# A change to a kernel

A Trainium2 kernel in raw Bass. Each change is traced through the code before it is run; then its result is given, and at the end why.

## The inputs

From the reference program:

~~~python
kernel_name = 'mk_decoder_postln_d1_seqx_r4_542f23'
~~~

The reference program's inputs, by name, type and shape:

~~~text
x: float32 [8, 512, 256]
ctx_1024: float32 [8, 512, 256]
L0_attn_Wqkv: float32 [256, 768]
L0_attn_Wout: float32 [256, 256]
L0_xattn_w_q: float32 [256, 256]
L0_xattn_b_q: float32 [256]
L0_xattn_w_k: float32 [256, 256]
L0_xattn_b_k: float32 [256]
L0_xattn_w_v: float32 [256, 256]
L0_xattn_b_v: float32 [256]
L0_xattn_w_o: float32 [256, 256]
L0_xattn_b_o: float32 [256]
L0_ffn_gate_w: float32 [8, 256]
L0_ffn_we_gate: float32 [8, 256, 256]
L0_ffn_we_up: float32 [8, 256, 256]
L0_ffn_we_down: float32 [8, 256, 256]
L0_ffn_ws_gate: float32 [512, 256]
L0_ffn_ws_up: float32 [512, 256]
L0_ffn_ws_down: float32 [256, 512]
~~~

## The kernel

This version passes the check below. Parts that the changes do not touch are left out, as marked.

~~~python
import concourse.bass as bass
from concourse import mybir
from contextlib import ExitStack
from dataclasses import dataclass, field
import numpy as np
F32 = mybir.dt.float32
F32R = mybir.dt.float32r
ALU = mybir.AluOpType
ACT = mybir.ActivationFunctionType
AX = mybir.AxisListType
P = 128
B, T, D = 8, 512, 256
H, HD = 16, 16
TT = T // P
FC = D // P
HG = 4
NG = H // HG
HM = H // FC
NSC, RING = 3, 4
# ... lines 20 to 25 left out
NMAX = H * TT
# ... lines 27 to 33 left out
FIRST, SECOND = 0, 1
SELF, CROSS = 0, 1
LAG = 2
TASKS = {
# ... lines 38 to 80 left out
AHEAD = 3
GATE = B + 3
# ... lines 83 to 90 left out
SPLIT = ("q", "k", "ck", "cq", "xt", "nt0", "nt1", "nm0", "nm1", "x", "c")
def exists(b):
    return not isinstance(b, int) or 0 <= b < B
def shifted(table, k):
    return {s: [(kind, n, k + off) for kind, n, off in table[s] if exists(k + off)] for s in table}
@dataclass
class Half:
# ... lines 98 to 122 left out
    def ring_users(self):
        users = []
        for s in range(STEPS):
            turn = self.maxima(s)
# ... lines 127 to 133 left out
    def owners(self):
# ... lines 135 to 148 left out
    return kind in PER and kind not in ("x", "c")
def job_at(kind):
    return NM_AT if kind in ("nm0", "nm1") else JOB_AT
# ... lines 152 to 158 left out
        before = (CROSS, b - 3) if exists(b - 3) else (SELF, b - 1)
    else:
        before = (SELF, b + LAG) if exists(b + LAG) else (CROSS, b - 1)
# ... lines 162 to 168 left out
def first(k, before=None):
# ... lines 170 to 173 left out
def second(k, before=None):
# ... lines 175 to 193 left out
def behind_loop():
# ... lines 195 to 204 left out
    post = Half("post", shifted(TASKS[FIRST], B + 2), last, None, None, c7, c6, c7, result={14: B - 1})
    return [seventh, fifth, sixth, last, post]
def upto(kind, b, n):
    return b * PER[kind] + n + 1
def upto_x1b(b):
    return b * (TT + 1) + TT
def wait_alone(eng, s, value, met, least):
    value = value if isinstance(value, int) else eng.snap(eng.to_reg(value))
    eng.wait_ge(met, least)
    eng.wait_ge(s, value)
# ... lines 215 to 222 stand in the diff
            return ctx.enter_context(nc.sbuf_tensor(name, shape, dt))
        def sem(name):
            return ctx.enter_context(nc.semaphore(name))
        stage = sb("stage", [P, FC, SLOTS, T], F32R)
        nf = sb("nf", [P, 2, FC, T], F32R)
        ot = sb("ot", [P, NG, T])
# ... lines 229 to 258 left out
        one = sb("one", [P, 1])
# ... lines 260 to 270 left out
        lo_done = {k: sem(f"{k}_lo") if k in ("q", "k", "x", "c") else read[k] for k in SPLIT}
# ... lines 272 to 276 left out
        smax_done, max_done, st_done, exp_done, pv_done, oev_done = (
# ... lines 278 to 311 left out
        def _(sp):
# ... lines 313 to 327 left out
            def stack(inst, before, g):
# ... lines 329 to 331 left out
                if before:
                    free = before[1] * NMAX + 4 * TT * (g + 1)
                    free = free if isinstance(free, int) else sp.snap(sp.to_reg(free))
# ... lines 335 to 432 left out
        def _(pool):
# ... lines 434 to 447 left out
            def split_lo(kind, b, n, out, value, high):
                pool.wait_ge(hi_done[kind], upto(kind, b, n))
                nc.gpsimd.tensor_tensor(out, value, high.bitcast(F32), ALU.subtract).then_inc(lo_done[kind], 1)
# ... lines 451 to 506 left out
        def _(act):
# ... lines 508 to 524 left out
            def split_hi(kind, b, n, out, value, bias=None):
                if kind in job_done and kind not in ("q", "k"):
                    act.wait_ge(job_done[kind], upto(kind, b, n))
                if bias is None:
                    ins = nc.scalar.activation(out, value, ACT.Copy)
                else:
                    ins = nc.scalar.activation(out, value, ACT.Identity, bias=bias)
                ins.then_inc(hi_done[kind], 1)
# ... lines 533 to 550 left out
            def task(kind, n, b, slot):
# ... lines 552 to 559 left out
                if kind in ("v", "cv"):
                    a = SELF if kind == "v" else CROSS
                    room = values_room((a, b))
                    held = b - 2 if isinstance(b, int) and room != 2 and values_room((a, b - 1)) == 2 else b - 1
# ... lines 564 to 620 left out
            def half(h):
                if h.name == "own0":
                    act.wait_ge(w_ready, 3)
                for s in range(STEPS):
                    if h.name == "second" and isinstance(h.k, int) and h.k == -1:
# ... lines 626 to 631 left out
                            share_of_stack(0)
                        if s == 7:
# ... lines 634 to 639 stand in the diff
                    for j in range(HG):
                        if j == NM_AT + 1:
                            for kind, n, b in h.table.get(s, []):
                                if kind in ("nm0", "nm1"):
                                    rows_hi(kind, n, b, h.slots[kind, n], h.cur, h.prv)
                        if h.cur:
# ... lines 646 to 652 left out
                            nc.scalar.activation(prob[:, s % 2, j, :], ps_sc[:, score_bank(h.cur, HG * s + j), :],
                                                 ACT.Exp, scale=HD ** -0.5).then_inc(exp_done[a], 1)
                    if s == 0 and h.tail:
                        head_outputs(h.tail, h.older, NG - 1)
# ... lines 657 to 664 stand in the diff
            def weights_lo(of, at):
                dve.wait_ge(w_hi, at)
                nc.vector.tensor_tensor(w[:, LO, :, of], staged_self[:, :, of], w[:, HI, :, of].bitcast(F32),
                                        ALU.subtract).then_inc(w_ready, 1)
            weights_lo(QK, 2)
            def split_lo(kind, b, n, out, high, value, bias=None):
                dve.wait_ge(hi_done[kind], upto(kind, b, n))
                if bias is None:
                    ins = nc.vector.tensor_tensor(out, value, high.bitcast(F32), ALU.subtract)
                else:
                    ins = nc.vector.scalar_tensor_tensor(out=out, in0=value, scalar=bias, in1=high.bitcast(F32),
                                                         op0=ALU.add, op1=ALU.subtract)
                ins.then_inc(read[kind], 1)
# ... lines 678 to 689 left out
            def task(kind, n, b, slot):
# ... lines 691 to 749 left out
                if kind in ("w0", "w1"):
# ... lines 751 to 763 left out
                    nc.vector.tensor_tensor(res[:, at, :], bank(slot).rearrange("p (t n) -> p t n", t=2),
                                            (x1c if a else xin)[:, at, :], ALU.add).then_inc(read[kind], 1)
# ... lines 766 to 771 left out
            def half(h):
                slots = h.slots
                for s in range(STEPS):
                    turn = h.maxima(s)
# ... lines 776 to 783 left out
                    for j in range(HG):
                        if j == NM_AT + 1:
                            for kind, n, b in h.table.get(s, []):
                                if kind in ("nm0", "nm1"):
                                    task(kind, n, b, slots[kind, n])
                        if turn:
# ... lines 790 to 795 stand in the diff
            pe.wait_ge(consts, 6)
            pe.wait_ge(w_hi, 1)
            def products(out, pairs):
                parts = [(a, b) for a, b in ((HI, HI), (HI, LO), (LO, HI))]
                for n, (l, r) in enumerate(pairs):
                    for k, (a, b) in enumerate(parts):
                        ins = nc.tensor.matmul(out, l(a), r(b), start=(n == 0 and k == 0),
                                               stop=(n == len(pairs) - 1 and k == len(parts) - 1))
                return ins
            def free(user):
                if user and user[0] == "max":
                    (a, b), n = user[1:]
                    pe.wait_ge(max_done[a], b * NMAX + n + 1)
                elif user:
                    kind, n, b = user
                    pe.wait_ge(read[kind], upto(kind, b, n))
# ... lines 812 to 823 left out
            def turn(n, slot, src):
                for t in range(TT):
                    ins = nc.tensor.transpose(bank(slot)[:, P * t:P * t + P], src[:, t, P * n:P * n + P], ident[:, :])
                return ins
# ... lines 828 to 870 left out
            def scores(inst, before, s, j):
                (a, b), g, c = inst, s // TT, s % TT
                h, n = HG * g + j, HG * s + j
                if n >= NSC:
                    pe.wait_ge(exp_done[a], b * NMAX + n - NSC + 1)
                elif before:
                    m = max(m for m in range(NMAX) if score_bank(before, m) == score_bank(inst, n))
                    pe.wait_ge(exp_done[before[0]], before[1] * NMAX + m + 1)
                if c == 0 and j == 0:
                    pe.wait_ge(mrow_in[a][g % 2], b * 128 + (g // 2) * 64 + 64)
                rows = slice(SIDE * (h % 2), SIDE * (h % 2) + NPROD + 2)
                nc.tensor.matmul(ps_sc[:, score_bank(inst, n), :], qk[rows, 1, h // 2, P * c:P * c + P], qk[rows, 0, h // 2, :],
                                 start=True, stop=True).then_inc(st_done[a], 1)
            def head_outputs(inst, before, s):
                (a, b), g, c = inst, s // TT, s % TT
                pe.wait_ge(exp_done[a], b * NMAX + HG * s + HG)
# ... lines 887 to 889 left out
                if c == 0:
                    if g:
                        pe.wait_ge(oev_done[a], b * NG + g)
                    elif before:
                        pe.wait_ge(oev_done[before[0]], before[1] * NG + NG)
                for j in range(HG):
                    ins = nc.tensor.matmul(ps_out[32 * j:32 * j + 32, :], va[:, values_room(inst), c, HG * g + j, :],
                                           prob[:, s % 2, j, :], start=(c == 0), stop=(c == TT - 1),
                                           tile_position=(0, 32 * j))
# ... lines 899 to 918 stand in the diff
                    pe.wait_ge(consts, 10)
                if h.name == "own2":
                    pe.wait_ge(consts, 11)
                owners, slots = (h.before.owners() if h.before else [None] * RING), h.slots
# ... lines 923 to 927 left out
                for s in range(STEPS):
                    turn = h.maxima(s)
                    for j in range(HG):
# ... lines 931 to 935 left out
                        if h.cur:
                            scores(h.cur, h.prv, s, j)
                        if turn:
                            inst, n = turn[j]
                            scores_max(inst, n, take(("max", inst, n), ("max", inst[0], n)))
                        for kind, n, b in h.table.get(s, []):
# ... lines 942 to 954 stand in the diff
EXPERTS = list(range(NE, NE + NSHARED)) + list(range(NE))
NX = len(EXPERTS)
I = 256
IC = I // P
CAP = -(-5 * B * T * 2 // (4 * NE))
PLACES = NE * CAP
CH = 256
CT = CH // P
NCH = CAP // CH
# ... lines 964 to 968 left out
ROUTE_STEPS = 29
SELECTED = 16
CHOSEN = 19
TOKENS = B * T
ROW_W, ROW_N = D, D + NE
ROW = D + 2 * NE
PICKS = 3
KEPT = NCH
HELD = 4
EARLY = 2
# ... lines 979 to 999 stand in the diff
        def sem(name):
            return ctx.enter_context(nc.semaphore(name))
        w1 = sb("we1", [P, 2, 3, FC, I], F32R)
        before = sb("before", [P, P], BF16)
# ... lines 1004 to 1009 left out
        sg = sb("sg", [P, 2, T])
        h = sb("h", [P, 2, T])
        hf = sb("hf", [P, 2, 2, IC, T], F32R)
        ym = sb("ym", [P, MARGIN, TT, D])
        st6 = sb("st62", [P, 2, TT, 6])
# ... lines 1015 to 1027 stand in the diff
        extra = sb("extra", [P, CT, 1])
        dest = sb("dest", [P, KEPT, CT], U32)
        ys = sb("ys", [P, NCH, CT, D])
# ... lines 1031 to 1034 left out
        ps_gu, ps_dn, ps_t = banks
        logits = ps_t[:, 1, 0:TT * NE].rearrange("p (t e) -> p t e", t=TT)
        counts = ps_t[:, 1, P:P + (TT + 1) * NE].rearrange("p (t e) -> p t e", e=NE)
        w_in = [sem("w_in0"), sem("w_in1")]
# ... lines 1039 to 1046 stand in the diff
        sums_out = [sem(f"sums_out{q}") for q in range(MARGIN)]
        scattered = [sem(f"scattered{q}") for q in range(HELD)]
        xs_in = [sem(f"xs_in{c}") for c in range(NCH)]
        picked = sem("picked")
        added = [sem(f"added{c}") for c in range(NCH)]
        even_in = [sem(f"even_in{s}") for s in range(3)]
        last_done, total_done, moments_done, rstd_done, norm_done = (
            sem("last_done"), sem("total_done"), sem("moments_done"), sem("rstd2d"), sem("norm_done"))
        out_done = sem("out_done")
        TURNS, NJ = (B - AHEAD) * FC, len(JOBS)
        PER_BLOCK = 16 * 2 * TT
        block = ctx.enter_context(nc.Block())
        def after(eng, s, value):
            if not (isinstance(value, int) and value <= 0):
                eng.wait_ge(s, value)
        def by_pairs(eng, count, body, unit=1):
# ... lines 1063 to 1101 left out
        def _(sp):
            def load_block(i):
                sp.dma_start(xin[:, i % HELD, :, 0:D], odd_rows[i]).then_inc(x_in[i % HELD], 16)
            def load_weights(n, expert):
                sp.dma_start(wraw[:, n % 2, :, :, :], w_moe[expert]).then_inc(w_in[n % 2], 16)
# ... lines 1107 to 1111 left out
            load_weights(2, EXPERTS[2])
            for i in range(B):
                if i + HELD < B:
                    sp.wait_ge(scattered[i % HELD], PER_BLOCK * (i // HELD + 1))
                    if i + HELD == B - 1:
                        sp.wait_ge(x2_out, B * 16)
# ... lines 1118 to 1132 stand in the diff
                    if is_chunk(g - 1):
                        wait_alone(sp, picked, PICKS * g, x_in[0], 16)
                        wait_alone(sp, xt_done, TURNS + g, x_in[0], 16)
                    load_chunk(g + NCH - 1, (j - 1) % NCH)
                e = 2 * kk + j // NCH
                if j % NCH == 3 and (not isinstance(e, int) or 1 <= e < NE - 3):
                    wait_alone(sp, w_lo, e + 2 + NSHARED, x_in[0], 16)
# ... lines 1140 to 1143 left out
            for c in range(NCH):
                sp.wait_ge(added[c], 16 * CT * (NE - 1))
            sp.wait_ge(dn_done, of_chunk(CHUNKS - NCH - 1))
            for n in range(6):
                load_even(n)
            for c in range(NCH):
                sp.wait_ge(added[c], 16 * CT * NE)
# ... lines 1151 to 1161 left out
        def _(pool):
# ... lines 1163 to 1183 left out
            def add(kk, j):
# ... lines 1185 to 1219 left out
            for pair in range(2):
# ... lines 1221 to 1224 left out
                nc.gpsimd.tensor_tensor(rstd[:, q, at, :], mv[:, q, at, 1:2], eps[:, at, :], ALU.add).then_inc(last_done, 1)
                nc.gpsimd.tensor_tensor(shift[:, q, at, :], mv[:, q, at, 0:1], mone[:, at, :], ALU.mult).then_inc(last_done, 1)
# ... lines 1227 to 1229 left out
                nc.gpsimd.tensor_tensor(shift[:, q, at, :], shift[:, q, at, :], rstd[:, q, at, :], ALU.mult).then_inc(last_done, 1)
        @block.scalar
        def _(act):
            def split_hi(at, par, loaded):
                act.wait_ge(w_in[par], 16 * (loaded - 1 + par))
                nc.scalar.activation(weights[at][:, HI, :, :, :].rearrange("p a f i -> p (a f i)"),
                                     wraw[:, par, :, :, :].rearrange("p a f i -> p (a f i)"),
                                     ACT.Copy).then_inc(w_hi, 1)
            def x_hi(i, f):
                act.wait_ge(xt_done, (i - AHEAD) * FC + f + 1)
                nc.scalar.activation(xf[:, i, HI, f, :], ps_t[:, 0, :], ACT.Copy).then_inc(xhi_done, 1)
            def table(function, i):
# ... lines 1242 to 1248 stand in the diff
                    act.wait_ge(h_done, of_chunk(CHUNKS - 2 + c))
                elif j:
                    act.wait_ge(h_done, of_job(j - 1, c))
                nc.scalar.activation(sg[:, c, :], ps_gu[:, 2 * c, :], ACT.Silu).then_inc(silu_done, 1)
            def h_hi(j, c):
                act.wait_ge(h_done, of_job(j, c))
                if c == 0:
                    if j in (LATE, LATE + 1):
                        act.wait_ge(dn_done, of_chunk(CHUNKS - 2 + j - LATE))
                    elif j >= 2:
                        act.wait_ge(dn_done, of_job(j - 2, 1))
                nc.scalar.activation(hf[:, j % 2, HI, c, :], h[:, c, :], ACT.Copy).then_inc(hhi_done, 1)
            def keep(j):
                for pair in range(2):
                    act.wait_ge(dn_done, of_job(j, pair))
                    if j >= B + MARGIN:
                        act.wait_ge(total_done, 2 * (j - MARGIN - B) + pair + 1)
                    if pair == 0 and MARGIN <= j < B + MARGIN:
                        act.wait_ge(sums_out[j % MARGIN], 16 * (j // MARGIN))
                    nc.scalar.activation(ym[:, j % MARGIN, 2 * pair:2 * pair + 2, :].rearrange("p t d -> p (t d)"),
                                         ps_dn[:, pair, :], ACT.Copy).then_inc(ym_done, 1)
            def keep_logits(i):
                act.wait_ge(products_done, i + 1)
                if i:
# ... lines 1273 to 1283 stand in the diff
                if i:
                    h_hi(i, 0)
                gate(i, 1)
                if i + 1 < B:
                    keep_logits(i + 1)
# ... lines 1289 to 1307 stand in the diff
                    act.wait_ge(gu_done, gu_of_chunk(g - 2, 1))
                else:
                    act.wait_ge(gu_done, gu_of_job(LATE - 2 + g, 3))
                nc.scalar.activation(xf[:, B - 2 + p, HI, :, 0:CH], ps_t[:, p, :].rearrange("p (f t) -> p f t", f=FC),
                                     ACT.Copy).then_inc(xhi_done, 1)
# ... lines 1313 to 1319 left out
            def chunk(kk, j):
# ... lines 1321 to 1325 left out
                act.wait_ge(gu_done, gu_of_chunk(g, 0))
                act.wait_ge(h_done, of_chunk(g - 2))
                nc.scalar.activation(sg[:, p, :], ps_gu[:, 2 * p, :], ACT.Silu).then_inc(silu_done, 1)
# ... lines 1329 to 1331 left out
                else:
                    act.wait_ge(dn_done, of_job(LATE - 2 + g, 1))
                nc.scalar.activation(hf[:, p, HI, :, 0:CH], h[:, p, :].rearrange("p (c t) -> p c t", c=IC),
                                     ACT.Copy).then_inc(hhi_done, 1)
# ... lines 1336 to 1341 left out
            keep(LATE - 1)
            by_pairs(act, CHUNKS, chunk, NCH)
            def norm(n):
                act.wait_ge(rstd_done, 4 * n + 4)
                for t in range(TT):
# ... lines 1347 to 1353 stand in the diff
                    if j == LATE and c == 0:
                        weigh(CHUNKS - 1, 1, NCH - 1, NE - 1)
                    if c == 1 and LATE < j:
# ... lines 1357 to 1362 stand in the diff
                    act.wait_ge(last_done, 2 * t + 4)
                nc.scalar.activation(total(B - 1)[:, t, :], total(B - 1)[:, t, :], ACT.Identity, scale=rstd[:, (B - 1) % 2, t, :],
                                     bias=shift[:, (B - 1) % 2, t, :]).then_inc(norm_done, 1)
        @block.vector
        def _(dve):
            nc.vector.memset(sel[:, TT, :], 0.0).then_inc(w_lo, 1)
            nc.vector.memset(carry[:, :, :], 0.0).then_inc(ready, 2)
            def split_lo(at, par, n):
                dve.wait_ge(w_hi, n)
                nc.vector.tensor_tensor(weights[at][:, LO, :, :, :].rearrange("p a f i -> p (a f i)"),
                                        wraw[:, par, :, :, :].rearrange("p a f i -> p (a f i)"),
                                        weights[at][:, HI, :, :, :].rearrange("p a f i -> p (a f i)").bitcast(F32),
                                        ALU.subtract).then_inc(w_lo, 1)
            def x_lo(i, f):
                dve.wait_ge(xhi_done, (i - AHEAD) * FC + f + 1)
                nc.vector.tensor_tensor(xf[:, i, LO, f, :], ps_t[:, 0, :], xf[:, i, HI, f, :].bitcast(F32),
                                        ALU.subtract).then_inc(xlo_done, 1)
            dve.wait_ge(ready, 2)
            v = nc.vector
            mx, total_e, inv, top1, j1, top2, j2, den = (r4[:, k, :, :] for k in range(8))
# ... lines 1383 to 1434 stand in the diff
                step(v.tensor_tensor(prod[:, :, :, :].rearrange("p c t e -> p c (t e)"),
                                     choice[:, :, :, :].rearrange("p c t e -> p c (t e)"),
                                     pos.rearrange("p t e -> p (t e)").unsqueeze(1).to_broadcast([P, 2, TT * NE]),
                                     ALU.mult))
                step(v.tensor_reduce(place2[:, :, :].rearrange("p c t -> p (c t)"),
                                     prod[:, :, :, :].rearrange("p c t e -> p (c t) e"), axis=AX.X, op=ALU.add))
# ... lines 1441 to 1447 left out
            def product(j, c):
                dve.wait_ge(silu_done, of_job(j, c))
                dve.wait_ge(gu_done, gu_of_job(j, 2 * c + 1))
                if j == LATE:
                    dve.wait_ge(hlo_done, of_chunk(CHUNKS - 2 + c))
                elif j:
                    dve.wait_ge(hlo_done, of_job(j - 1, c))
                nc.vector.tensor_tensor(h[:, c, :], ps_gu[:, 2 * c + 1, :], sg[:, c, :], ALU.mult).then_inc(h_done, 1)
            def h_lo(j, c):
# ... lines 1457 to 1466 stand in the diff
                    product(0, 1)
                if AHEAD <= i + 1 < B:
                    x_lo(i + 1, 1)
                h_lo(i, 0)
                if i == 0:
                    h_lo(0, 1)
                take_counts(i)
                place(i)
# ... lines 1475 to 1488 stand in the diff
                if is_chunk(g - 1):
                    dve.wait_ge(picked, PICKS * g)
                number_of = xs[:, c, :, ROW_N:ROW_N + 1]
                nc.vector.scalar_tensor_tensor(out=extra[:, :, :], in0=number_of, scalar=0.0, in1=spare[:, c, :, :],
                                               op0=ALU.is_equal, op1=ALU.mult).then_inc(picked, 1)
                nc.vector.tensor_copy(cw[:, c, :, :], xs[:, c, :, bass.ds(ROW_W + e, 1)]).then_inc(picked, 1)
                dve.wait_ge(picked, PICKS * g + 1)
                nc.vector.scalar_tensor_tensor(out=dest[:, c, :].unsqueeze(2), in0=number_of, scalar=float(TOKENS),
                                               in1=extra[:, :, :], op0=ALU.add, op1=ALU.add).then_inc(picked, 1)
            def chunk_lo(g, p):
                dve.wait_ge(xhi_done, TURNS + g + 1)
                x_part = xf[:, B - 2 + p, :, :, 0:CH]
                nc.vector.tensor_tensor(x_part[:, LO, :, :], ps_t[:, p, :].rearrange("p (f t) -> p f t", f=FC),
                                        x_part[:, HI, :, :].bitcast(F32), ALU.subtract).then_inc(xlo_done, 1)
            def chunk(kk, j):
# ... lines 1504 to 1508 left out
                dve.wait_ge(gu_done, gu_of_chunk(g, 1))
                dve.wait_ge(hlo_done, of_chunk(g - 2))
                nc.vector.tensor_tensor(h[:, p, :], ps_gu[:, 2 * p + 1, :], sg[:, p, :], ALU.mult).then_inc(h_done, 1)
# ... lines 1512 to 1533 left out
            def moments(n):
                q = n % 2
                if n < EARLY:
                    sum_in(dve, n)
                else:
                    add_kept(n)
                for t in range(TT):
                    if n >= EARLY and t % 2 == 0:
                        dve.wait_ge(total_done, 2 * n + t // 2 + 1)
                    stats(n, t)
                if n >= 2:
                    dve.wait_ge(norm_done, TT * (n - 1))
                for t in range(TT):
                    dve.wait_ge(moments_done, 2 * TT * n + TT + t)
                    nc.vector.bn_aggr(mv[:, q, t, :], st6[:, q, t, :]).then_inc(moments_done, 1)
            def last_moments():
# ... lines 1550 to 1552 left out
                for pair in range(2):
# ... lines 1554 to 1556 left out
                    nc.vector.tensor_tensor(mine, ps_dn[:, pair, :], mine, ALU.add).then_inc(total_done, 1)
                    dve.wait_ge(total_done, 2 * n + pair + 1)
                    for t in (2 * pair, 2 * pair + 1):
                        stats(n, t)
# ... lines 1561 to 1567 stand in the diff
                    if j == LATE:
# ... lines 1569 to 1574 stand in the diff
            def products(o, pairs):
                parts = ((HI, HI), (HI, LO), (LO, HI))
                for n, (l, r) in enumerate(pairs):
                    for k, (a, b) in enumerate(parts):
                        ins = nc.tensor.matmul(o, l(a), r(b), start=(n == 0 and k == 0),
                                               stop=(n == len(pairs) - 1 and k == len(parts) - 1))
                return ins
            def turn(i, f):
                if f == 0:
                    pe.wait_ge(x_in[i % HELD], 16 * (i // HELD + 1))
                after(pe, xlo_done, (i - AHEAD) * FC + f)
                for t in range(TT):
                    ins = nc.tensor.transpose(ps_t[:, 0, P * t:P * t + P], xin[:, i % HELD, t, P * f:P * f + P],
                                              ident[:, :])
                ins.then_inc(xt_done, 1)
            def count(i):
                pe.wait_ge(step_done, i * ROUTE_STEPS + SELECTED)
# ... lines 1592 to 1595 left out
                ins.then_inc(cnt_done, 1)
# ... lines 1597 to 1609 left out
            def down_pair(j, pair):
                i, n = JOBS[j]
                if pair == 0:
                    pe.wait_ge(hlo_done, of_job(j, IC - 1))
                if j == LATE:
                    pe.wait_ge(ym_done, out_of_chunk(CHUNKS - 2 + pair, CT - 1))
# ... lines 1616 to 1626 left out
            def score(i):
                after(pe, xlo_done, (i - AHEAD) * FC + FC)
                products(ps_t[0:NE, 0, :], [(lambda a, f=f: wg[:, a, f, :], lambda b, f=f: xf[:, i, b, f, :])
                                            for f in range(FC)]).then_inc(products_done, 1)
            def turn_logits(i):
                pe.wait_ge(kept_done, i + 1)
                after(pe, ready, i + 2)
# ... lines 1634 to 1642 stand in the diff
            turn_logits(1)
# ... lines 1644 to 1654 stand in the diff
                gate_or_up(i, 1, 0)
                count(i)
                gate_or_up(i, 1, 1)
# ... lines 1658 to 1663 stand in the diff
            def chunk_turn(g, p, c, e):
                pe.wait_ge(xs_in[c], 16 * (e + 1))
# ... lines 1666 to 1675 left out
            def chunk_down(g, p, at):
                pe.wait_ge(hlo_done, of_chunk(g))
                if is_chunk(g - 2):
                    pe.wait_ge(ym_done, out_of_chunk(g - 2, CT - 1))
                else:
                    pe.wait_ge(ym_done, out_of_job(LATE - 1, g))
# ... lines 1682 to 1686 left out
            def chunk(kk, j):
# ... lines 1688 to 1693 left out
                for kind in range(2):
# ... lines 1695 to 1699 left out
                    ins.then_inc(gu_done, 1)
                if is_chunk(g - 1):
                    chunk_down(g - 1, 1 - p, 2 + (j - 1) % (2 * NCH) // NCH)
            pe.wait_ge(w_lo, 2)
# ... lines 1704 to 1717 left out
            down(NJ - 1)
SCRATCH = {"x2": [TOKENS + CAP, D], "hbm_self": [FC, P, SLOTS, T], "hbm_cross": [FC, P, SLOTS, T],
           "slots_x": [CHUNKS, P, CT, ROW], "sums": [TOKENS + CAP, D]}
BANKS = {"ps_gu": 4, "ps_dn": 2, "ps_t": 2}
def banks_ahead(nc):
# ... lines 1723 to 1734 stand in the diff
                    scratch["x2"], scratch["hbm_self"], scratch["hbm_cross"], scratch["slots_x"],
                    scratch["sums"], ap["w_moe"][EXPERTS[0]], ap["w_gate"], ap["index"], ap["numbers"], x2_out, rooms, banks, held, made)
    moe_phase(nc, scratch["x2"], scratch["slots_x"], scratch["sums"], ap["w_moe"], out, x2_out, rooms, banks, held, made)
def layout(inp):
    f = {k: np.asarray(v) for k, v in inp.items()}
# ... lines 1740 to 1752 left out
    gate = np.concatenate([f["L0_ffn_we_gate"], shared(f["L0_ffn_ws_gate"])]).transpose(0, 2, 1)
# ... lines 1754 to 1781 left out
~~~

## The check

Each version is built for the chip and then run in the instruction-level simulator with its race detector on. The run must end, and the outputs must be finite and agree with the reference within bounds. A version can fail by a data race, a semaphore race, a deadlock, NaN or inf, wrong values, a read of memory that it has not written, or a refusal by the build. The simulator fills memory that was never written with NaN and refuses most reads of bytes that still belong to an earlier tile.

## Change 1, to the kernel above

~~~diff
--- before.py
+++ after.py
@@ -215,8 +215,8 @@
 def attention_phase(nc, x, xT, cT, w_att, tables, b_cols, bo_rows, x2, hbm_self, hbm_cross, slots_x, sums,
                     w_first, w_gate, index, numbers, x2_out, rooms, banks, held, made):
     expert_rooms, block_rooms, raw_rooms = rooms
-    ident, wg, wgraw, idx, tok, spare, by_expert = held
-    gu_done, products_done, kept_done, logits_done = made
+    ident, wg, wgraw, idx, tok, spare, by_expert, r4, r32, choice, sel = held
+    gu_done, products_done, kept_done, logits_done, shift_done, rexp_done, step_done = made
     ps_gu, _, ps_t = banks
     with ExitStack() as ctx:
         def sb(name, shape, dt=F32):
@@ -634,6 +634,12 @@
                             share_of_stack(1)
                     if h.name == "own0" and s == 6:
                         weights_hi(REST, staged_rest)
+                    if h.name == "post" and s == 5:
+                        act.wait_ge(products_done, 1)
+                        nc.scalar.activation(by_expert[:, :], ps_gu[0:NE, 3, :], ACT.Copy).then_inc(kept_done, 1)
+                    if h.name == "post" and s == 13:
+                        act.wait_ge(shift_done, 1)
+                        nc.scalar.activation(r32[:, 1, :, :], r32[:, 0, :, :], ACT.Exp).then_inc(rexp_done, 1)
                     for kind, n, b, slots in h.behind(s):
                         if kind not in ("nm0", "nm1"):
                             task(kind, n, b, slots.get((kind, n)))
@@ -657,8 +663,6 @@
                     if h.cur and s % TT == 0 and s:
                         head_outputs(h.cur, h.prv, s // TT - 1)
             every_period(act, half)
-            act.wait_ge(products_done, 1)
-            nc.scalar.activation(by_expert[:, :], ps_t[0:NE, 0, :], ACT.Copy).then_inc(kept_done, 1)
         @block.vector
         def _(dve):
             nc.vector.memset(qk[32:SIDE, 1, :, :].bitcast(F32), 1.0).then_inc(w_ready, 1)
@@ -790,6 +794,8 @@
                             inst, n = turn[j]
                             maximum(inst, h.prv if inst is h.cur else h.cur or h.prv, n, slots["max", inst[0], n])
             every_period(dve, half)
+            choose_experts(dve, nc.vector, 0, ps_gu[:, 3, 0:TT * NE].rearrange("p (t e) -> p t e", t=TT), r4, r32, choice,
+                           idx[:, 0, :, :], sel, logits_done, shift_done, rexp_done, step_done)
         @block.tensor
         def _(pe):
             pe.wait_ge(w_ready, 2)
@@ -899,20 +905,21 @@
                 ins.then_inc(pv_done[a], 1)
             def first_block(c, kind):
                 if (c, kind) == (0, 0):
-                    pe.wait_ge(lo_done["c"], upto("c", GATE, 0))
-                    pe.wait_ge(lo_done["xt"], upto("xt", B, 1))
                     pe.wait_ge(exp_done[CROSS], B * NMAX)
-                    pe.wait_ge(oev_done[CROSS], B * NG)
+                if (c, kind) == (1, 1):
+                    pe.wait_ge(shift_done, 1)
                 products(ps_gu[:, 2 * c + kind, :], [(lambda a, f=f: expert_rooms[:, 0, a, kind, f, P * c:P * c + P],
                                 lambda p, f=f: block_rooms[:, 0, p, f, :]) for f in range(FC)]).then_inc(gu_done, 1)
-            def first_logits(owners):
-                free(owners[2])
-                products(ps_t[0:NE, 0, :], [(lambda a, f=f: wg[:, a, f, :], lambda p, f=f: block_rooms[:, 0, p, f, :])
-                                            for f in range(FC)]).then_inc(products_done, 1)
-                free(owners[3])
+            def first_score():
+                pe.wait_ge(lo_done["c"], upto("c", GATE, 0))
+                pe.wait_ge(lo_done["xt"], upto("xt", B, 1))
+                pe.wait_ge(oev_done[CROSS], B * NG)
+                products(ps_gu[0:NE, 3, :], [(lambda a, f=f: wg[:, a, f, :], lambda p, f=f: block_rooms[:, 0, p, f, :])
+                                             for f in range(FC)]).then_inc(products_done, 1)
+            def first_logits():
                 pe.wait_ge(kept_done, 1)
                 for t in range(TT):
-                    ins = nc.tensor.transpose(ps_t[:, 1, NE * t:NE * t + NE], by_expert[:, P * t:P * t + P], ident[0:NE, 0:NE])
+                    ins = nc.tensor.transpose(ps_gu[:, 3, NE * t:NE * t + NE], by_expert[:, P * t:P * t + P], ident[0:NE, 0:NE])
                 ins.then_inc(logits_done, 1)
             def half(h):
                 if h.name == "own0":
@@ -942,13 +949,14 @@
                             if is_job(kind) and j == job_at(kind):
                                 job(kind, n, b, take((kind, n, b), (kind, n)))
                     if h.name == "post" and s == 4:
+                        first_score()
+                    if h.name == "post" and s == 8:
                         first_block(0, 0)
-                    if h.name == "post" and s == 8:
+                        first_logits()
+                    if h.name == "post" and s == 10:
                         first_block(0, 1)
-                    if h.name == "post" and s == 10:
                         first_block(1, 0)
                         first_block(1, 1)
-                        first_logits(owners)
             every_period(pe, half)
 NE = 8
 NSHARED = 2
@@ -979,21 +987,55 @@
 JOBS = [(i, 0) for i in range(B)] + [(i, 1) for i in range(B - EARLY, B)] + [(i, 1) for i in range(B - EARLY)]
 LATE = B + EARLY
 MARGIN = 4
-MOMENTS_AT = {(12, 0): 0, (12, 1): 1, (13, 0): 2, (13, 1): 3, (14, 0): 4, (15, 0): 5, (15, 1): 6}
-NORM_AT = {(12, 1): 0, (13, 0): 1, (13, 1): 2, (14, 0): 3, (14, 1): 4, (15, 1): 5}
+MOMENTS_AT = {(12, 0): 0, (12, 1): 1, (13, 0): 2, (13, 1): 3, (14, 0): 4, (14, 1): 5}
+NORM_AT = {(12, 1): 0, (13, 0): 1, (13, 1): 2, (14, 0): 3}
 SPARE_P = 32
 SPARE_A = CAP // (B * SPARE_P)
 ROOMS = {"we": [3, 2, 3, FC, I], "x2f": [B, 2, FC, T], "weraw": [2, 3, FC, I]}
 def rooms_ahead(nc):
     with ExitStack() as ctx:
         return [ctx.enter_context(nc.sbuf_tensor(name, [P] + ROOMS[name], F32 if name == "weraw" else F32R)) for name in ROOMS]
+def wide(a):
+    return a.to_broadcast([P, TT, NE])
+def make_step(eng, step_done, i, done):
+    def step(ins):
+        done[0] += 1
+        ins.then_inc(step_done, 1)
+        eng.wait_ge(step_done, i * ROUTE_STEPS + done[0])
+    return step
+def choose_experts(eng, v, i, logits, r4, r32, choice, number, sel, logits_done, shift_done, rexp_done, step_done):
+    mx, total_e, inv, top1, j1, top2, j2 = (r4[:, k, :, :] for k in range(7))
+    shifted, e, s, eq, cand, rest = (r32[:, k, :, :] for k in range(6))
+    one, two = (choice[:, c, :, :] for c in range(2))
+    done = [0]
+    step = make_step(eng, step_done, i, done)
+    eng.wait_ge(logits_done, i + 1)
+    step(v.tensor_reduce(mx, logits, axis=AX.X, op=ALU.max))
+    v.tensor_tensor(shifted, logits, wide(mx), ALU.subtract).then_inc(shift_done, 1)
+    eng.wait_ge(rexp_done, i + 1)
+    step(v.tensor_reduce(total_e, e, axis=AX.X, op=ALU.add))
+    step(v.reciprocal(inv, total_e))
+    step(v.tensor_tensor(s, e, wide(inv), ALU.mult))
+    step(v.tensor_reduce(top1, s, axis=AX.X, op=ALU.max))
+    step(v.tensor_tensor(eq, s, wide(top1), ALU.is_equal))
+    step(v.tensor_tensor(cand, eq, number, ALU.mult))
+    step(v.tensor_reduce(j1, cand, axis=AX.X, op=ALU.min))
+    step(v.tensor_tensor(one, number, wide(j1), ALU.is_equal))
+    step(v.scalar_tensor_tensor(out=rest, in0=one, scalar=-2.0, in1=s, op0=ALU.mult, op1=ALU.add))
+    step(v.tensor_reduce(top2, rest, axis=AX.X, op=ALU.max))
+    step(v.tensor_tensor(eq, rest, wide(top2), ALU.is_equal))
+    step(v.tensor_tensor(cand, eq, number, ALU.mult))
+    step(v.tensor_reduce(j2, cand, axis=AX.X, op=ALU.min))
+    step(v.tensor_tensor(two, number, wide(j2), ALU.is_equal))
+    step(v.tensor_tensor(sel[:, 0:TT, :], one, two, ALU.add))
+    assert done[0] == SELECTED, done
 def moe_phase(nc, x2, slots_x, sums, w_moe, out, x2_out, rooms, banks, held, made):
     with ExitStack() as ctx:
         def sb(name, shape, dt=F32):
             return ctx.enter_context(nc.sbuf_tensor(name, shape, dt))
         expert_rooms, xf, wraw = rooms
-        ident, wg, wgraw, idx, tok, spare, by_expert = held
-        gu_done, products_done, kept_done, logits_done = made
+        ident, wg, wgraw, idx, tok, spare, by_expert, r4, r32, choice, sel = held
+        gu_done, products_done, kept_done, logits_done, shift_done, rexp_done, step_done = made
         sums_room = sb("totals", [P, 9, TT, D])
         for name in ("x2f", "weraw"):
             sb("held_" + name, [P] + ROOMS[name])
@@ -1015,13 +1057,9 @@
         mv = sb("mv2", [P, 2, TT, 2])
         rstd = sb("rstd2", [P, 2, TT, 1])
         shift = sb("shift", [P, 2, TT, 1])
-        r4 = sb("r4", [P, 8, TT, 1])
-        r32 = sb("r32", [P, 9, TT, NE])
-        choice = sb("choice", [P, 2, TT, NE])
         prod = sb("prod", [P, 2, TT, NE])
         place2 = sb("place2", [P, 2, TT])
         scat = sb("scat", [P, HELD, 2, TT], U32)
-        sel = sb("sel", [P, TT + 1, NE], BF16)
         carry = sb("carry", [P, 1, NE])
         xs = sb("xs", [P, NCH, CT, ROW])
         cw = sb("cw", [P, KEPT, CT, 1])
@@ -1039,8 +1077,7 @@
         w_hi, w_lo, consts, ready = sem("we_hi"), sem("we_lo"), sem("consts2"), sem("ready")
         x_in = [sem(f"x2_in{q}") for q in range(HELD)]
         xt_done, xhi_done, xlo_done = sem("xt2_done"), sem("xhi_done"), sem("xlo_done")
-        shift_done, exp_done, step_done, cnt_done = (
-            sem("shift_done"), sem("rexp_done"), sem("step_done"), sem("cnt_done"))
+        cnt_done = sem("cnt_done")
         silu_done, h_done, hhi_done, hlo_done = (
             sem("silu_done"), sem("h_done"), sem("hhi_done"), sem("hlo_done"))
         dn_done, ym_done = sem("dn_done"), sem("ym_done")
@@ -1118,15 +1155,18 @@
                     load_block(i + HELD)
                 sp.wait_ge(ym_done, out_of_job(i, 1))
                 sp.dma_start(even_rows[i], ym[:, i % MARGIN, :, :]).then_inc(sums_out[i % MARGIN], 16)
-                if i < 3:
-                    sp.wait_ge(w_lo, i + 2)
-                    load_weights(i + 3, EXPERTS[i + 3])
+                if i == 6:
+                    sp.wait_ge(w_lo, 2)
+                    load_weights(3, EXPERTS[3])
             def load_chunk(g, c):
                 sp.dma_start(xs[:, c, :, :], slots_x[g]).then_inc(xs_in[c], 16)
             for i in range(B - HELD, B):
                 sp.wait_ge(scattered[i % HELD], PER_BLOCK * (i // HELD + 1))
             for g in range(NCH - 1):
                 load_chunk(g, g)
+            for n in (4, 5):
+                sp.wait_ge(w_lo, n - 1)
+                load_weights(n, EXPERTS[n])
             def chunk(kk, j):
                 g = chunk_of(kk, j)
                 if is_chunk(g + NCH - 1):
@@ -1242,7 +1282,7 @@
                 nc.scalar.activation(warm[:, int(function == ACT.Exp), i:i + 1], eps[:, 0, :], function)
             def scores(i):
                 act.wait_ge(shift_done, i + 1)
-                nc.scalar.activation(r32[:, 1, :, :], r32[:, 0, :, :], ACT.Exp).then_inc(exp_done, 1)
+                nc.scalar.activation(r32[:, 1, :, :], r32[:, 0, :, :], ACT.Exp).then_inc(rexp_done, 1)
             def gate(j, c):
                 act.wait_ge(gu_done, gu_of_job(j, 2 * c))
                 if j == LATE:
@@ -1273,11 +1313,8 @@
                     act.wait_ge(logits_done, i)
                 nc.scalar.activation(by_expert[:, :], ps_t[0:NE, 0, :], ACT.Copy).then_inc(kept_done, 1)
             act.wait_ge(consts, 7)
-            scores(0)
             table(ACT.Silu, 0)
             for i in range(B):
-                if AHEAD <= i + 1 < B:
-                    x_hi(i + 1, 0)
                 gate(i, 0)
                 if AHEAD <= i + 1 < B:
                     x_hi(i + 1, 1)
@@ -1289,19 +1326,23 @@
                 if i == 0:
                     h_hi(0, 0)
                 h_hi(i, 1)
+                if AHEAD <= i + 2 < B:
+                    x_hi(i + 2, 0)
                 if i + 1 < B:
                     table(ACT.Exp, i + 1)
                     scores(i + 1)
                     table(ACT.Silu, i + 1)
                 if i:
                     keep(i - 1)
-                if 1 <= i + 1 < 4:
-                    split_hi(i + 1, (i + 1) % 2, (i + 1) // 2 + 1)
+                if i == 5:
+                    split_hi(1, 1, 1)
             for j in range(B, LATE):
                 for c in range(IC):
                     gate(j, c)
                     h_hi(j, c)
                 keep(j - 1)
+                n = j - B + 2
+                split_hi(n, n % 2, n // 2 + 1)
             def chunk_hi(g, p):
                 act.wait_ge(xt_done, TURNS + g + 1)
                 if is_chunk(g - 2):
@@ -1347,7 +1388,7 @@
                     nc.scalar.activation(total(n)[:, t, :], total(n)[:, t, :], ACT.Identity, scale=rstd[:, n % 2, t, :],
                                          bias=shift[:, n % 2, t, :]).then_inc(norm_done, 1)
             weigh(CHUNKS - 2, 0, NCH - 2, NE - 1)
-            for j in range(LATE, NJ):
+            for j in range(LATE, NJ - 1):
                 for c in range(IC):
                     gate(j, c)
                     h_hi(j, c)
@@ -1357,6 +1398,13 @@
                         keep(j - 1)
                     if (j, c) in NORM_AT:
                         norm(NORM_AT[j, c])
+            for c in range(IC):
+                gate(NJ - 1, c)
+            norm(B - 4)
+            for c in range(IC):
+                h_hi(NJ - 1, c)
+            keep(NJ - 2)
+            norm(B - 3)
             norm(B - 2)
             for t in range(TT):
                 if t % 2 == 0:
@@ -1383,52 +1431,23 @@
             shifted, e, s, eq, cand, rest, pos, past, weight = (r32[:, k, :, :] for k in range(9))
             one, two = (choice[:, c, :, :] for c in range(2))
             number, first_place = (idx[:, c, :, :] for c in range(2))
-            def wide(a):
-                return a.to_broadcast([P, TT, NE])
-            def make_step(i, done):
-                def step(ins):
-                    done[0] += 1
-                    ins.then_inc(step_done, 1)
-                    dve.wait_ge(step_done, i * ROUTE_STEPS + done[0])
-                return step
             def choose(i):
-                done = [0]
-                step = make_step(i, done)
-                dve.wait_ge(logits_done, i + 1)
-                step(v.tensor_reduce(mx, logits, axis=AX.X, op=ALU.max))
-                v.tensor_tensor(shifted, logits, wide(mx), ALU.subtract).then_inc(shift_done, 1)
-                dve.wait_ge(exp_done, i + 1)
-                step(v.tensor_reduce(total_e, e, axis=AX.X, op=ALU.add))
-                step(v.reciprocal(inv, total_e))
-                step(v.tensor_tensor(s, e, wide(inv), ALU.mult))
-                step(v.tensor_reduce(top1, s, axis=AX.X, op=ALU.max))
-                step(v.tensor_tensor(eq, s, wide(top1), ALU.is_equal))
-                step(v.tensor_tensor(cand, eq, number, ALU.mult))
-                step(v.tensor_reduce(j1, cand, axis=AX.X, op=ALU.min))
-                step(v.tensor_tensor(one, number, wide(j1), ALU.is_equal))
-                step(v.scalar_tensor_tensor(out=rest, in0=one, scalar=-2.0, in1=s, op0=ALU.mult, op1=ALU.add))
-                step(v.tensor_reduce(top2, rest, axis=AX.X, op=ALU.max))
-                step(v.tensor_tensor(eq, rest, wide(top2), ALU.is_equal))
-                step(v.tensor_tensor(cand, eq, number, ALU.mult))
-                step(v.tensor_reduce(j2, cand, axis=AX.X, op=ALU.min))
-                step(v.tensor_tensor(two, number, wide(j2), ALU.is_equal))
-                step(v.tensor_tensor(sel[:, 0:TT, :], one, two, ALU.add))
-                assert done[0] == SELECTED, done
+                choose_experts(dve, v, i, logits, r4, r32, choice, number, sel, logits_done, shift_done, rexp_done, step_done)
             def weigh_choice(i):
                 done = [SELECTED]
-                step = make_step(i, done)
+                step = make_step(dve, step_done, i, done)
                 step(v.scalar_tensor_tensor(out=den, in0=top1, scalar=1e-20, in1=top2, op0=ALU.add, op1=ALU.add))
                 step(v.reciprocal(inv, den))
                 step(v.tensor_tensor(weight, s, wide(inv), ALU.mult))
                 assert done[0] == CHOSEN, done
             def take_counts(i):
-                step = make_step(i, [CHOSEN])
+                step = make_step(dve, step_done, i, [CHOSEN])
                 dve.wait_ge(cnt_done, i + 1)
                 step(v.tensor_tensor(pos, counts[:, 0:TT, :], carry[:, :, :].to_broadcast([P, TT, NE]), ALU.add))
                 v.tensor_tensor(carry[:, :, :], carry[:, :, :], counts[:, TT:TT + 1, :], ALU.add).then_inc(ready, 1)
             def place(i):
                 q, done = i % HELD, [CHOSEN + 1]
-                step = make_step(i, done)
+                step = make_step(dve, step_done, i, done)
                 step(v.tensor_scalar(past, pos, float(CAP), float(PLACES), ALU.is_ge, ALU.mult))
                 step(v.tensor_tensor(pos, pos, first_place, ALU.add))
                 step(v.tensor_tensor(pos, pos, past, ALU.add))
@@ -1457,10 +1476,7 @@
                 dve.wait_ge(hhi_done, of_job(j, c))
                 nc.vector.tensor_tensor(hf[:, j % 2, LO, c, :], h[:, c, :], hf[:, j % 2, HI, c, :].bitcast(F32),
                                         ALU.subtract).then_inc(hlo_done, 1)
-            choose(0)
             for i in range(B):
-                if AHEAD <= i + 1 < B:
-                    x_lo(i + 1, 0)
                 weigh_choice(i)
                 product(i, 0)
                 if i == 0:
@@ -1475,14 +1491,18 @@
                 if i:
                     product(i, 1)
                     h_lo(i, 1)
-                if 1 <= i < 4:
-                    split_lo(i, i % 2, i)
+                if i == 6:
+                    split_lo(1, 1, 1)
+                if AHEAD <= i + 2 < B:
+                    x_lo(i + 2, 0)
                 if i + 1 < B:
                     choose(i + 1)
             for j in range(B, LATE):
                 for c in range(IC):
                     product(j, c)
                     h_lo(j, c)
+                n = j - B + 2
+                split_lo(n, n % 2, n)
             def pick(g, c, e):
                 after(dve, added[c], 16 * CT * e)
                 dve.wait_ge(xs_in[c], 16 * (e + 1))
@@ -1561,7 +1581,7 @@
                     for t in range(2):
                         dve.wait_ge(moments_done, 2 * TT * n + 4 * pair + 1 + t)
                         nc.vector.bn_aggr(mv[:, q, 2 * pair + t, :], st6[:, q, 2 * pair + t, :]).then_inc(moments_done, 1)
-            for j in range(LATE, NJ):
+            for j in range(LATE, NJ - 1):
                 for c in range(IC):
                     product(j, c)
                     h_lo(j, c)
@@ -1569,6 +1589,11 @@
                         add_kept(c)
                     if (j, c) in MOMENTS_AT:
                         moments(MOMENTS_AT[j, c])
+            for c in range(IC):
+                product(NJ - 1, c)
+            for c in range(IC):
+                h_lo(NJ - 1, c)
+            moments(B - 2)
             last_moments()
         @block.tensor
         def _(pe):
@@ -1634,9 +1659,13 @@
                 for t in range(TT):
                     ins = nc.tensor.transpose(logits[:, t, :], by_expert[:, P * t:P * t + P], ident[0:NE, 0:NE])
                 ins.then_inc(logits_done, 1)
+            def turn_ahead(i):
+                pe.wait_ge(kept_done, i)
+                turn(i, 0)
             score(1)
             gate_or_up(1, 0, 0)
             pe.wait_ge(consts, 7)
+            pe.wait_ge(w_lo, 1)
             count(0)
             gate_or_up(1, 0, 1)
             gate_or_up(1, 1, 0)
@@ -1644,11 +1673,10 @@
             gate_or_up(1, 1, 1)
             score(2)
             down(0)
+            turn_ahead(AHEAD)
             count(1)
             turn_logits(2)
             for i in range(2, B):
-                if i + 1 < B:
-                    turn(i + 1, 0)
                 gate_up(i, 0)
                 if i + 1 < B:
                     turn(i + 1, 1)
@@ -1658,6 +1686,8 @@
                 if i + 1 < B:
                     score(i + 1)
                 down_pair(i - 1, 0)
+                if i + 2 < B:
+                    turn_ahead(i + 2)
                 if i + 1 < B:
                     turn_logits(i + 1)
                 down_pair(i - 1, 1)
@@ -1723,12 +1753,14 @@
     with ExitStack() as ctx:
         return [ctx.enter_context(nc.psum_tensor(name, [P, n, T], F32)) for name, n in BANKS.items()]
 HELD_ROOMS = {"ident": [P, P], "wg": [P, 2, FC, NE], "wgraw": [P, FC, NE], "idx": [P, 2, TT, NE], "tok": [P, TT, 1],
-              "spare": [P, NCH, CT, 1], "by_expert": [NE, T]}
+              "spare": [P, NCH, CT, 1], "by_expert": [NE, T], "r4": [P, 8, TT, 1], "r32": [P, 9, TT, NE],
+              "choice": [P, 2, TT, NE], "sel": [P, TT + 1, NE]}
+HELD_TYPES = {"wg": F32R, "sel": BF16}
 def program(nc, ap, scratch, out):
     with ExitStack() as ctx:
         x2_out = ctx.enter_context(nc.semaphore("x2_out"))
-        made = [ctx.enter_context(nc.semaphore(n)) for n in ("gu_done", "products_done", "kept_done", "logits_done")]
-        held = [ctx.enter_context(nc.sbuf_tensor(n, shape, F32R if n == "wg" else F32)) for n, shape in HELD_ROOMS.items()]
+        made = [ctx.enter_context(nc.semaphore(n)) for n in ("gu_done", "products_done", "kept_done", "logits_done", "shift_done", "rexp_done", "step_done")]
+        held = [ctx.enter_context(nc.sbuf_tensor(n, shape, HELD_TYPES.get(n, F32))) for n, shape in HELD_ROOMS.items()]
         phases(nc, ap, scratch, out, x2_out, rooms_ahead(nc), banks_ahead(nc), held, made)
 def phases(nc, ap, scratch, out, x2_out, rooms, banks, held, made):
     attention_phase(nc, ap["x"], ap["xT"], ap["cT"], ap["w_att"], ap["tables"], ap["b_cols"], ap["bo_rows"],
~~~

### Trace

1. The diff in order.
 - Attention unpacks `r4, r32, choice, sel` and `shift_done, rexp_done, step_done`, now held across both phases.
 - ACT, half "post": by_expert copy at s 5 from `ps_gu[0:NE, 3, :]`, exp of r32 at s 13; the old copy after the halves is gone.
 - DVE: `choose_experts(..., 0, ...)` after its halves.
 - PE: `first_score` at s 4, `first_block(0,0)` and `first_logits` at s 8, the other blocks at s 10. Logits move from ps_t to ps_gu bank 3, and `free(owners[2])`, `free(owners[3])` go.
 - `choose` becomes a module function; MOMENTS_AT and NORM_AT shrink.
 - MoE: weight splits for n = 1..3 and loads for n = 3..5 come later; the first transpose of a block comes earlier (`turn_ahead`); the last job is reordered; PE gains `pe.wait_ge(w_lo, 1)`.
 - HELD_ROOMS grows and HELD_TYPES is new.

2. Bank 3 at `first_score`. Does it overwrite a live ps_out or a live score? It waits `oev_done[CROSS]` at B*NG = 32, the last evacuation. That follows the last head_outputs, which waits `exp_done[a]` at 7*64 + 4*15 + 4 = 512 = B*NMAX. So both uses are over even without the direct exp wait. The lo waits for "c" and "xt" sit here too, before first_block on the same queue, so the removed copies are covered.

3. The chain in bank 3. The score raises products_done to 1; ACT copies it and raises kept_done to 1; PE waits kept_done before transposing into columns 0..31. DVE waits logits_done 1, reduces, then subtracts with `.then_inc(shift_done, 1)`. `first_block(1, 1)` writes bank 3 after shift_done 1. The subtraction is the last read of logits, so both the overlap and the collision warned of by the Trainium skill (PSUM) close.

4. Can the shift wait lock? PE at post s 10 waits for DVE, which reaches choose_experts only after its whole post half; ACT at s 13 waits for the same increment. A PE ring job after s 10, or an ACT result from s 13 on that DVE consumes, would form a cycle. The task tables are left out. The old code left block 0's logits in ps_t[:, 1] from s 10 until MoE, which argues against much ring use afterwards. The printed lines show no cycle. The ACT wait at s 5 raises the same question about its `behind` tasks; those lines are also left out.

5. Ring owners of ps_t. Without `free(owners[2])`, may `score(1)` write ps_t bank 0 over an unread result? PE has waited shift_done, so DVE finished its attention work. ACT readers depend on the phase boundary. MoE also puts new SBUF tensors over attention's rooms and memsets them at once, so the boundary between the two Blocks must order the engines; the printed lines show no conflicting access.

6. choose_experts operands. Steps counted: max 1, total 2, reciprocal 3, s 4, top1 5, eq 6, cand 7, j1 8, one 9, rest 10, top2 11, eq 12, cand 13, j2 14, two 15, sel 16 = SELECTED. weigh_choice continues at 17. Every dependent DVE step waits its own increment, as the Trainium skill (Vector engine) asks for read-after-write. `e` is written by ACT under rexp_done. The one operand from elsewhere is `idx[:, 0]`, now read inside attention; its load and any wait are left out. MoE's printed DVE code never waits for it either, so its arrival is established in attention, but whether ahead of this DVE point is not visible.

7. sel and count(0). Previously the memset of `sel[:, TT, :]` preceded choose(0) on DVE, so step_done covered it. Now choose(0) precedes it. PE's new wait for w_lo 1 is met by that memset alone, since DVE's first split raises w_lo to 2. Closed.

8. Weights. ACT at i 5: `split_hi(1, 1, 1)` waits w_in[1] at 16; w_hi 1. DVE at i 6 gives w_lo 2. SP at i 6 then loads 3 into wraw[1]. j = 8: n = 2, w_in[0] at 16, w_lo 3; j = 9: n = 3, w_in[1] at 32, w_lo 4. SP loads 4 at w_lo 3 and 5 at w_lo 4. The reuse of each half is ordered. SP reaches load 3 after ym_done for job 6, produced by ACT at i 7, before ACT needs it at j 9.

9. turn_ahead. `turn_ahead(3)` waits kept_done 3: attention gives 1, keep_logits(1) 2, keep_logits(2) 3, so bank 0 has been read. ACT at i 1 does keep_logits(2), then h_hi(1,1), then x_hi(3,0). Is h_hi(1,1) blocked? It needs product(1,1), after take_counts(1), after PE count(1), after turn_ahead(3); that needs only keep_logits(2), earlier on ACT. No cycle. Next, turn(3,1) waits xlo_done 1, given by DVE before choose(2). Middle: i 3, turn_ahead(5) waits kept_done 5 and xlo_done 4; block 5's load needs scattered[1] and ym_done of job 0, both earlier. Last: i 5, turn_ahead(7) needs load 7, after ym_done of job 2, kept at ACT i 3. xhi order is (3,0), (3,1), (4,0) on both engines, matching the counts.

10. The tail, NJ = 16. DVE at (14,1) runs moments(5), waiting norm_done 16 = norm(3) at ACT (14,0). Job 15: both gates, norm(4), both h_hi, keep(14), norm(5), norm(6). moments(6) waits norm_done 20 = norm(4), issued before h_hi(15), and the ym of keep(14), which needs total_done 5 and 6 from moments(2). gate(15,1) waits only h_done of job 14. Norm order stays 0..6, so mv and rstd halves are reused only after their reader.

11. Space: 128 + 1152 + 256 + 80 = 1616 bytes per partition added to attention, whose total cannot be formed. MoE drops the same rooms.

12. Weighing: the MoE reorderings close in counts, and bank 3 closes through shift_done. The riskiest new access is DVE's read of idx inside attention, followed by PE's wait on shift_done at s 10; the deciding lines for both are left out. For the bank 3 reuse, `pe.wait_ge(shift_done, 1)` is the closing line. The forecast is a pass, with a race on idx or a cycle in "post" as the remaining risk.

Verdict before the run: it passes the check (chance of passing: 69 in 100).

### Result

The version passed the check. It also gave the right result on a Trainium2 chip.

## Why change 1 passed

A near version failed with a data race:

~~~text
RaceCondition: Single-core race (core 0)
READ(sel) without proper synchronization with prior op WRITE(sel) which is DVE instruction #1560, but this READ is only synchronized with DVE instructions through #1559.
Prior Instruction I-14111 : DVE Memset out=[dt.uint32@sel_set+16:[[20, 128], [1, 4]]] mode=Const constant=0  update:S[we_lo]++1
Current Instruction I-15657 :  PE Matmult wait:S[step_done]>=16 out=[dt.float32@ps_t_set+640:[[1024, 128], [1, 40]]] in=[dt.bfloat16@sel_set:[[40, 128], [1, 40]], dt.bfloat16@before_set:[[128, 128], [1, 128]]] start_tensor_calc=True stop_tensor_calc=False tile_size=(128, 128) tile_position=(0, 0) 
~~~

From that version to this one:

~~~diff
--- before.py
+++ after.py
@@ -1666,4 +1666,5 @@
             gate_or_up(1, 0, 0)
             pe.wait_ge(consts, 7)
+            pe.wait_ge(w_lo, 1)
             count(0)
             gate_or_up(1, 0, 1)
~~~

The place that could most easily break is the last row of `sel`. `nc.vector.memset(sel[:, TT, :], 0.0).then_inc(w_lo, 1)` stayed in the second phase, while block 0's `choose_experts` moved into the first. On DVE the memset used to stand before the sixteen steps; now it follows them. `count(0)` waits step_done at `i * ROUTE_STEPS + SELECTED`, which is 16 for block 0, and the sixteenth step writes only `sel[:, 0:TT, :]`.

The near version's message shows the gap. The PE Matmult waits only `S[step_done]>=16` and reads all 40 columns of sel. It is synchronized with DVE through #1559, while the Memset is #1560. That Memset covers four uint32 at +16, the eight bf16 of row TT, and raises `we_lo`.

The one differing line, `pe.wait_ge(w_lo, 1)`, names this increment. The next increment of w_lo on DVE is `split_lo(1, 1, 1)` at i 6, behind the memset, so the value 1 can come only from the memset. The rule, from the code and the message: a wait on the increment of a DVE compute instruction covers that instruction and the compute that DVE issued before it, not what follows.

In the kernel before the change the memset stood before `choose(0)`, so step_done at 16 covered it. The near version on a chip: not run.

The trace in hindsight. The forecast was right. Step 7 decided it: the memset now follows choose(0), and only the w_lo wait covers it. Step 12 ranked idx and bank 3 above this place.

Step 5 is false in "so DVE finished its attention work": at shift_done 1, steps 2 to 16 of `choose_experts` remain; only DVE's halves are done. Step 9 is false in "that needs only keep_logits(2)": `turn` with f 0 also waits `x_in[i % HELD]`, here block 3's load at 16. Step 10 is false in "gate(15,1) waits only h_done of job 14": `gate` also waits `gu_done` at `gu_of_job(j, 2 * c)`.

Steps 4, 5 and 6 rested on left-out lines: the post tables, the phase boundary and the load of idx. The pass settles for the checker that no cycle or race arises there; the correct chip result agrees.

To carry over. When a change moves the steps behind a semaphore count ahead of an initialising memset on the same engine, check each reader that waited on that count: it no longer covers the memset, and the reader needs something that does, such as a wait on the memset's own increment.
